# A change to a kernel

A Trainium2 kernel in raw Bass. Each change is traced through the code before it is run; then its result is given, and at the end why.

## The inputs

From the reference program:

~~~python
kernel_name = 'mk_xattn_ffn_d2_seqx_r8_4af030'
~~~

The reference program's inputs, by name, type and shape:

~~~text
x: float32 [64, 128, 128]
ctx_1024: float32 [64, 77, 128]
mask_BxS2_bk0: bool [64, 77]
L0_xattn_ln_x_w: float32 [128]
L0_xattn_ln_x_b: float32 [128]
L0_xattn_ln_l_w: float32 [128]
L0_xattn_ln_l_b: float32 [128]
L0_xattn_Wq: float32 [128, 512]
L0_xattn_Wkv: float32 [128, 1024]
L0_xattn_q_scale: float32 [64]
L0_xattn_k_scale: float32 [64]
L0_xattn_Wo: float32 [512, 128]
L0_xattn_ln_o_w: float32 [128]
L0_xattn_ln_o_b: float32 [128]
L0_ffn_weight_q: int8 [128, 128]
L0_ffn_weight_scale: float32 [128]
L0_ffn_bias: float32 [128]
L1_xattn_We: float32 [128, 128]
L1_xattn_W2: float32 [128, 128]
L1_ffn_Wr: float32 [8, 128]
L1_ffn_br: float32 [8]
L1_ffn_W1: float32 [8, 512, 128]
L1_ffn_b1: float32 [8, 512]
L1_ffn_W2: float32 [8, 128, 512]
L1_ffn_b2: float32 [8, 128]
~~~

## The kernel

This version passes the check below. Parts that the changes do not touch are left out, as marked.

~~~python
import math
from contextlib import ExitStack
import concourse.bass as bass
from concourse import mybir
F32 = mybir.dt.float32
F32R = mybir.dt.float32r
BF16 = mybir.dt.bfloat16
I32 = mybir.dt.int32
U32 = mybir.dt.uint32
I8 = mybir.dt.int8
U8 = mybir.dt.uint8
ALU = mybir.AluOpType
ACT = mybir.ActivationFunctionType
AX = mybir.AxisListType.X
P = 128
LN_EPS = 1e-5
L2_EPS = 1e-12
SIM_SCALE = 8.0
EXP_ROOM = 80.0
MASKED = -1e30
LN_LIFT = 20
LN2 = math.log(2.0)
VW = 96
Q_EPS = 1e-6
Q_MAX = 127.0
ROUND = 1.5 * 2.0 ** 23
G = 4
FILL = 20000.0
DEEP = 3
PAD_R = 3
TABLE_R = PAD_R + 3 + 3 + 1 + 6
def latent_attention(nc, x_res, ctx_res, ident, sorted_rows, x, ctx, mask, ln_x_w, ln_x_b, ln_l_w, ln_l_b, Wq, Wkv,
                     q_scale, k_scale, Wo, ln_o_w, ln_o_b, E, second):
    B, S, D = x.shape
    M = ctx.shape[1]
    DH = q_scale.shape[0]
    INNER = Wq.shape[1]
    H = INNER // DH
    PAIRS = H // 2
    assert S == P and D == P and INNER == PAIRS * P and 2 * DH == P
    with ExitStack() as stack:
        def sb(name, shape, dt=F32):
            return stack.enter_context(nc.sbuf_tensor(name, shape, dt))
        def sem(name):
            return stack.enter_context(nc.semaphore(name))
# ... lines 46 to 100 left out
        ps = stack.enter_context(nc.psum_tensor("ps", [P, 8, 512], F32))
# ... lines 102 to 160 left out
        N_W = 14 * 16
        SETUP_V, SETUP_G, FIRST_G = 14, 9, 7
        def rounds(run, eng):
            for j in range(-1, 5):
                run(j, j % 2)
            with eng.Fori(0, (B - 8) // 2) as turn:
                run(5 + 2 * turn, 1, True)
                run(6 + 2 * turn, 0, True)
            for j in range(B - 3, B + 2):
                run(j, j % 2)
        def has(b, inside):
            return inside or 0 <= b < B
        block = stack.enter_context(nc.Block())
        @block.sync
        def _(sp):
            for n, lot in enumerate(lots):
                sp.dma_start(x_res[:, lot, 0:D], x[lot].rearrange("b s d -> s b d")).then_inc(ld_lot[n], 16)
                sp.wait_ge(ctx_zeroed, n + 1)
                sp.dma_start(ctx_res[0:M, lot, :], ctx[lot].rearrange("b m d -> m b d")).then_inc(ld_lot[n], 16)
                if n == 0:
                    sp.dma_start(mask_raw[0:B, 0:M], mask).then_inc(ld_w, 16)
                    for col, v in enumerate((ln_l_w, ln_l_b, ln_x_w, ln_x_b)):
                        sp.dma_start(ln_cols[:, col:col + 1], v.rearrange("(p a) -> p a", a=1)).then_inc(ld_w, 16)
                sp.wait_ge(ld_lot[n], 32)
                sp.sem_inc(tokens_in, lot.stop - lot.start)
                if n == 0:
                    sp.dma_start(qs_b[:, :], q_scale.partition_broadcast(P)).then_inc(ld_w, 16)
                    sp.dma_start(ks_b[:, :], k_scale.partition_broadcast(P)).then_inc(ld_w, 16)
                    sp.dma_start(lno_w[:, :], ln_o_w.partition_broadcast(P)).then_inc(ld_w, 16)
                    sp.dma_start(lno_b[:, :], ln_o_b.partition_broadcast(P)).then_inc(ld_w, 16)
            for dst, src in second:
                sp.dma_start(dst, src, allow_slow_non_contiguous=True).then_inc(second_in, 16)
            sp.wait_ge(setup_v, SETUP_V)
            sp.dma_start(sorted_rows[sorted_rows.shape[0] - E * P:, :].rearrange("(t p) w -> p t w", p=P),
                         fill[:, :, :].to_broadcast([P, E, D + 3])).then_inc(fill_out, 16)
            sp.wait_ge(fill_out, 16)
            sp.wait_ge(second_in, 16 * len(second))
        @block.scalar
        def _(act):
# ... lines 200 to 207 left out
            def run(j, par, inside=False):
                if has(j, inside):
                    act.wait_ge(qkT_done, 3 * j + 1)
                    for half in (0, 1):
                        rows = slice(half * DH, (half + 1) * DH)
                        last = nc.scalar.activation(q_hi[rows, :, half, :],
                                                    ps_qk[rows, 0, :].rearrange("p (t q) -> p t q", q=P),
                                                    ACT.Copy, scale=scale_col[rows, 2:3])
                    last.then_inc(qhi_done, 1)
                    for kt in (0, 1):
                        act.wait_ge(qkT_done, 3 * j + 2 + kt)
                        nc.scalar.activation(k_hi[:, kt, :], ps_qk[:, 1 + kt, :], ACT.Copy).then_inc(khi_done, 1)
                if has(j + 1, inside):
                    act.wait_ge(xct_sb, j + 2)
                    nc.scalar.activation(xc_hi[:, 1 - par, :, :], xc_t[:, 1 - par, :, :], ACT.Copy).then_inc(hi_done, 1)
                if has(j, inside):
                    for kt in (0, 1):
                        act.wait_ge(v_done, 2 * j + kt + 1)
                        nc.scalar.activation(v_sb[:, par, kt, :, 0:DH], ps_v[kt].rearrange("p (h d) -> p h d", d=DH),
                                             ACT.Copy).then_inc(v_copied, 1)
                if has(j + 1, inside):
                    for n in range(3):
                        act.wait_ge(qk_done, 3 * j + 4 + n)
                        nc.scalar.activation(sq[:, n * INNER:(n + 1) * INNER], ps_qk[:, n, :],
                                             ACT.Square).then_inc(sq_done, 1)
                def exps(before, units):
                    for done, n in enumerate(units, before):
                        act.wait_ge(sim_done, 4 * j + done + 1)
                        nc.scalar.activation(prob[:, n // 2, n % 2 * INNER:(n % 2 + 1) * INNER], ps_s[n], ACT.Exp,
                                             bias=(mask_now[:, par:par + 1] if n > 1 else
                                                   neg_shift[:, 0:1])).then_inc(exp_done, 1)
                act.wait_ge(var_ready, j + 4)
                if has(j + 1, inside):
                    act.wait_ge(ss_done, j + 2)
                nc.scalar.activation(rs_ln[:, :], var_in[:, :], ACT.Ln, scale=float(2 ** LN_LIFT)).then_inc(ln_done, 1)
                act.wait_ge(ln_done, j + 4)
                nc.scalar.activation(rs_y0[:, :], rs_ln[:, :], ACT.Exp, scale=-0.5,
                                     bias=lift_bias[:, 0:1]).then_inc(y0_done, 1)
                if has(j, inside):
                    exps(0, (0,))
                if has(j - 1, inside):
                    act.wait_ge(onT_done, j)
                    nc.scalar.activation(o_t[:, :], ps_ot, ACT.Copy).then_inc(ot_done, 1)
                if has(j, inside):
                    exps(1, (1, 3, 2))
# ... lines 253 to 258 left out
        def _(pool):
# ... lines 260 to 276 left out
            def run(j, par, inside=False):
                if has(j + 1, inside):
                    pool.wait_ge(hi_done, j + 2)
                    nc.gpsimd.tensor_tensor(xc_lo[:, 1 - par, :, :], xc_t[:, 1 - par, :, :],
                                            xc_hi[:, 1 - par, :, :].bitcast(F32), ALU.subtract).then_inc(lo_done, 1)
                if has(j + 3, inside):
                    pool.wait_ge(xc_mv, j + 4)
                    nc.gpsimd.tensor_tensor(var_tmp[:, :], xc_stat[:, 1 - par, :, 1], var_mul[:, :],
                                            ALU.mult).then_inc(var_t, 1)
                    pool.wait_ge(var_t, j + 4)
                    last = nc.gpsimd.tensor_tensor(var_in[:, 24:26], var_tmp[:, :], var_add[:, 0:2], ALU.add)
                if has(j - 2, inside):
                    pool.wait_ge(o_mv, j - 1)
                    last = nc.gpsimd.tensor_tensor(var_in[:, 26:27], o_stat[:, par, 1:2], var_add[:, 2:3], ALU.add)
                last.then_inc(var_ready, 1)
                pool.wait_ge(y0_done, j + 4)
                nc.gpsimd.tensor_tensor(rs_t1[:, :], rs_y0[:, :], rs_y0[:, :], ALU.mult).then_inc(nwt, 1)
                nc.gpsimd.tensor_scalar(rs_t3[:, :], rs_y0[:, :], -0.5, None, ALU.mult).then_inc(nwt, 1)
                pool.wait_ge(nwt, 4 * (j + 3) + 1)
                nc.gpsimd.tensor_tensor(rs_t2[:, :], rs_t1[:, :], var_in[:, :], ALU.mult).then_inc(nwt, 1)
                pool.wait_ge(nwt, 4 * (j + 3) + 3)
                nc.gpsimd.tensor_tensor(rs_t4[:, :], rs_t2[:, :], three[:, :], ALU.subtract).then_inc(nwt, 1)
                pool.wait_ge(nwt, 4 * (j + 3) + 4)
                nc.gpsimd.tensor_tensor(rstd[:, par, :], rs_t4[:, :], rs_t3[:, :], ALU.mult).then_inc(rs_ready, 1)
                if has(j, inside):
                    if inside or j > 1:
                        pool.wait_ge(x1_done, j - 1)
                    nc.gpsimd.tensor_tensor(x_b[:, par, :], x_res[:, bass.ds(j, 1), 0:D].rearrange("p a d -> p (a d)"),
                                            lno_b[:, :], ALU.add).then_inc(xb_done, 1)
                if has(j + 1, inside):
                    nc.gpsimd.tensor_copy(mask_now[:, 1 - par:2 - par], mask_bias[:, bass.ds(j + 1, 1)]).then_inc(mask_set, 1)
                if not inside and 0 <= j < len(lots) - 2:
                    nc.gpsimd.memset(ctx_res[:, lots[j + 2], :], 0.0).then_inc(ctx_zeroed, 1)
# ... lines 310 to 317 left out
        def _(dve):
            def run(j, par, inside=False):
                if has(j + 1, inside):
# ... lines 321 to 323 left out
                    for n in (0, 1):
                        last = nc.vector.tensor_scalar(xc_t[:, 1 - par, n, :], ps_xc[:, n * P:(n + 1) * P],
                                                       ln_cols[:, 2 * n:2 * n + 1], ln_cols[:, 2 * n + 1:2 * n + 2],
                                                       ALU.mult, ALU.add)
                    last.then_inc(xct_sb, 1)
                if has(j, inside):
                    dve.wait_ge(qhi_done, j + 1)
                    for half in (0, 1):
                        rows = slice(half * DH, (half + 1) * DH)
                        last = nc.vector.scalar_tensor_tensor(q_lo[rows, :, half, :],
                                                              ps_qk[rows, 0, :].rearrange("p (t q) -> p t q", q=P),
                                                              scale_col[rows, 2:3], q_hi[rows, :, half, :].bitcast(F32),
                                                              ALU.mult, ALU.subtract)
                    last.then_inc(qlo_done, 1)
# ... lines 338 to 345 left out
                if has(j + 3, inside):
                    dve.wait_ge(tokens_in, j + 4)
                    for n, res in enumerate((x_res, ctx_res)):
                        last = nc.vector.bn_stats(bn6[:, n, :], res[:, bass.ds(j + 3, 1), 0:D].rearrange("p a d -> p (a d)"))
                    last.then_inc(xc_bn, 1)
                if has(j - 2, inside):
# ... lines 352 to 387 left out
                if has(j + 3, inside):
                    for n, res in enumerate((x_res, ctx_res)):
                        last = nc.vector.tensor_scalar(xc_hat[:, 1 - par, n, :],
                                                       res[:, bass.ds(j + 3, 1), 0:D].rearrange("p a d -> p (a d)"),
                                                       xc_stat[:, 1 - par, n, 0:1], rstd[:, par, 24 + n:25 + n],
                                                       ALU.subtract, ALU.mult)
                    last.then_inc(hat_ready, 1)
                if has(j - 2, inside):
                    dve.wait_ge(o_cent, j - 1)
                    nc.vector.scalar_tensor_tensor(x_res[:, bass.ds(j - 2, 1), 0:D].rearrange("p a d -> p (a d)"),
                                                   o_c[:, par, :], rstd[:, par, 26:27], x_b[:, par, :],
                                                   ALU.mult, ALU.add).then_inc(x1_done, 1)
            dve.wait_ge(setup_p, 6)
            for part in (q_hi, q_lo):
# ... lines 402 to 420 left out
            nc.vector.tensor_scalar(neg_shift[:, :], qk_max[:, :], -SIM_SCALE, EXP_ROOM, ALU.mult,
                                    ALU.add).then_inc(setup_v, 1)
            dve.wait_ge(setup_v, 11)
            nc.vector.tensor_scalar(neg_shift[:, :], neg_shift[:, :], 0.0, None, ALU.min).then_inc(setup_v, 1)
# ... lines 425 to 428 left out
            nc.vector.tensor_scalar(mask_bias[:, :], mask_bias[:, :], neg_shift[:, 0:1], None,
                                    ALU.add).then_inc(setup_v, 1)
            rounds(run, dve)
        @block.tensor
        def _(pe):
            def product(dst, tok_hi, tok_lo, w):
                nc.tensor.matmul(dst, tok_hi, w_hi[:, w:w + INNER], start=True, stop=False)
                nc.tensor.matmul(dst, tok_hi, w_lo[:, w:w + INNER], start=False, stop=False)
                return nc.tensor.matmul(dst, tok_lo, w_hi[:, w:w + INNER], start=False, stop=True)
# ... lines 438 to 527 left out
def tile_table(nc, dve, table, routed, E, T, PART):
    n_r = [0]
    def step(ins):
        ins.then_inc(routed, 1)
        n_r[0] += 1
        dve.wait_ge(routed, n_r[0])
    nc.vector.tensor_copy(table["iota_f"][:, :], table["iota_i"][:, :])
    step(nc.vector.tensor_copy(table["base_f"][:, :], table["base_i"][:, :]))
    step(nc.vector.tensor_tensor(table["pad_f"][:, :], table["base_f"][:, :], table["total"][:, :], ALU.add))
    step(nc.vector.tensor_copy(table["pad_i"][:, :], table["pad_f"][:, :]))
    assert n_r[0] == PAD_R
    step(nc.vector.tensor_scalar(table["ntile"][:, :], table["total"][:, :], 1.0 / P, (P - 1.0) / P - 0.5 + 0.5 / P, ALU.mult, ALU.add))
    step(nc.vector.tensor_scalar(table["ntile"][:, :], table["ntile"][:, :], ROUND, None, ALU.add))
    step(nc.vector.tensor_scalar(table["ntile"][:, :], table["ntile"][:, :], ROUND, None, ALU.subtract))
    end, k, n = table["ntile"][:, :], 1, 0
    while k < E:
        dst = table["tend"][:, n % 2, :]
        nc.vector.tensor_copy(dst[:, 0:k], end[:, 0:k])
        step(nc.vector.tensor_tensor(dst[:, k:], end[:, k:], end[:, 0:E - k], ALU.add))
        end, k, n = dst, 2 * k, n + 1
    step(nc.vector.tensor_scalar(table["skip"][:, :], table["ntile"][:, :], -float(P), float(PART), ALU.mult, ALU.add))
    wide = [P, T, E]
    step(nc.vector.tensor_tensor(table["ended"][:, :, :], table["iota_f"][:, :].unsqueeze(2).to_broadcast(wide),
# ... lines 551 to 553 left out
    step(nc.vector.reduce_sum(table["trow"][:, :], table["skipped"][:, :, :], AX))
    step(nc.vector.tensor_scalar(table["texp_i"][:, :], table["texp"][:, :], float(E - 1), None, ALU.min))
    step(nc.vector.scalar_tensor_tensor(table["trow_i"][:, :], table["iota_f"][:, :], float(P), table["trow"][:, :], ALU.mult, ALU.add))
    assert n_r[0] == TABLE_R
def part_rows(B):
    return B * P + P
def ffn_xattn_route(nc, x_res, ctx_res, ident, w1_all, w2_all, table, stage, idx, sent, padded, sorted_rows, wq_raw, we_raw, w2_raw,
                    wr_t, ws_b, bias_b, br_b, F1, b1, F2, b2):
    B = ctx_res.shape[1]
    D = ctx_res.shape[2]
    E, F = F1.shape[0], F1.shape[1]
    C = F // P
    XW = x_res.shape[2]
    PART = part_rows(B)
    NG = B // G
    L = 3 * G
    with ExitStack() as stack:
        def sb(name, shape, dt=F32):
            return stack.enter_context(nc.sbuf_tensor(name, shape, dt))
        def sem(name):
            return stack.enter_context(nc.semaphore(name))
# ... lines 575 to 595 left out
        before = sb("before", [P, E])
# ... lines 597 to 632 left out
        ps = stack.enter_context(nc.psum_tensor("ps2", [P, 7, 512], F32))
        ps_q = stack.enter_context(nc.psum_tensor("ps_q", [P, 1024], BF16))
# ... lines 635 to 649 left out
        FIRST = 6
        def rounds(run, eng):
            for j in range(FIRST):
                run(j, j % 2, j // 2)
            with eng.Fori(0, (NG - 2 - FIRST) // 2) as turn:
                run(FIRST + 2 * turn, 0, FIRST // 2 + turn, True)
                run(FIRST + 1 + 2 * turn, 1, FIRST // 2 + turn, True)
            for j in range(NG - 2, NG + 5):
                run(j, j % 2, j // 2)
        def has(g, inside):
            return inside or 0 <= g < NG
        def after(eng, name, g, inside):
            if inside or g >= 0:
                eng.wait_ge(s[name], (g if inside else min(g, NG - 1)) + 1)
        def grp(res, g, w=slice(0, D)):
            return res[:, bass.ds(G * g, G), w]
        def one(res, g, i):
            return res[:, bass.ds(G * g + i, 1), 0:D].rearrange("p a d -> p (a d)")
        SP_FILLS = (E + 2) // 2
        def fill_up(eng, experts):
            eng.wait_ge(s["routed"], PAD_R)
            for e in experts:
                row = eng.value_load(table["pad_i"][0:1, e:e + 1], min_val=0, max_val=(E - 1) * PART + B * P)
                eng.dma_start(sorted_rows[bass.ds(row, P), :], table["fill"][:, :]).then_inc(padded, 16)
        block = stack.enter_context(nc.Block())
        @block.sync
        def _(sp):
            for e in range(E):
                sp.dma_start(w1_all[:, e, F:F + C], b1[e].rearrange("(c p) -> p c", p=P),
                             allow_slow_non_contiguous=True).then_inc(s["b_in"], 16)
                sp.dma_start(w2_all[:, e, F:F + D], b2[e].partition_broadcast(P)).then_inc(s["b_in"], 16)
            for e in range(E):
                if e > 3:
                    sp.wait_ge(s["wT_done"], 2 * (e - 3))
                sp.dma_start(w1_raw[:, e % 4], F1[e].rearrange("(c p) d -> p c d", p=P)).then_inc(ld_raw[e % 4], 16)
                sp.dma_start(w2e_raw[:, e % 4], F2[e]).then_inc(ld_raw[e % 4], 16)
            sp.wait_ge(s["b_in"], 16 * 2 * E)
            fill_up(sp, range(SP_FILLS))
        @block.scalar
        def _(act):
            act.wait_ge(s["setup_t"], 1)
            nc.scalar.activation(wq_t[:, :], ps_ctx[:, 0, :], ACT.Copy).then_inc(s["setup_c"], 1)
            nc.scalar.activation(we_t[:, :], ps_ctx[:, 1, :], ACT.Copy).then_inc(s["setup_c"], 1)
            nc.scalar.activation(w2_t[:, :], ps_ctx[:, 2, :], ACT.Copy).then_inc(s["setup_c"], 1)
            act.wait_ge(s["setup_g"], 3)
            nc.scalar.preload_act_table_set("natural_log_exp_and_others")
            def run(j, par, half, inside=False):
                if has(j - 2, inside):
                    after(act, "sinv_done", j - 2, inside)
                    after(act, "v2_done", j - 2, inside)
                    for i in range(G):
                        last = nc.scalar.activation(v_s[:, i, :], ps_v[:, i, :], ACT.Copy, scale=sinv[:, i:i + 1])
                    last.then_inc(s["vs_done"], 1)
                if has(j, inside) or has(j - 1, inside) or has(j - 3, inside):
                    act.wait_ge(s["a_var"], j + 1)
                    nc.scalar.activation(g_ln[:, :], g_var[:, :], ACT.Ln, scale=float(2 ** LN_LIFT)).then_inc(s["a_ln"], 1)
                    act.wait_ge(s["a_ln"], j + 1)
                    nc.scalar.activation(g_y0[:, :], g_ln[:, :], ACT.Exp, scale=-0.5, bias=lift2[:, 0:1]).then_inc(s["a_y0"], 1)
                if has(j - 1, inside):
                    after(act, "ke_done", j - 1, inside)
                    after(act, "sc_done", j - 2, inside)
                    nc.scalar.activation(ke_t[:, :, :], ps_ke, ACT.Copy).then_inc(s["ke_copied"], 1)
                if has(j - 1, inside):
                    after(act, "tbT_done", j - 1, inside)
                    nc.scalar.activation(tb_t[:, :, :], ps_t, ACT.Copy).then_inc(s["tb_copied"], 1)
                if has(j, inside):
                    after(act, "qT_done", j, inside)
                    nc.scalar.activation(q_t[:, :, :], ps_qt, ACT.Copy).then_inc(s["qt_copied"], 1)
                if has(j - 1, inside):
                    after(act, "nmax_done", j - 1, inside)
                    for i in range(G):
                        last = nc.scalar.activation(probs[:, i, :], ps_s[:, i, :], ACT.Exp, bias=nmax[:, i:i + 1],
                                                    accum_out=ssum[:, i:i + 1])
                    last.then_inc(s["pr_done"], 1)
                if has(j - 3, inside):
                    after(act, "tcT_done", j - 3, inside)
                    nc.scalar.activation(tc_t[:, :, :], ps_t, ACT.Copy).then_inc(s["tc_copied"], 1)
                if has(j, inside):
                    after(act, "ctxT_done", j, inside)
                    after(act, "ke_done", j - 1, inside)
                    after(act, "v2_done", j - 1, inside)
                    nc.scalar.activation(ctx_t[:, :, :], ps_ctx, ACT.Copy).then_inc(s["ctx_copied"], 1)
                if not inside and j > NG:
                    for e in (2 * (j - NG - 1), 2 * (j - NG - 1) + 1):
                        act.wait_ge(s["wT_done"], 2 * e + 1)
                        nc.scalar.activation(w1_all[:, e, 0:F], ps[:, 3, :], ACT.Copy).then_inc(s["w_copied"], 1)
                        act.wait_ge(s["wT_done"], 2 * e + 2)
                        nc.scalar.activation(w2_all[:, e, 0:F], ps[:, 1, :], ACT.Copy).then_inc(s["w_copied"], 1)
            rounds(run, act)
            fill_up(act, range(SP_FILLS, E))
        @block.gpsimd
        def _(pool):
# ... lines 742 to 759 left out
            def run(j, par, half, inside=False):
                if has(j, inside) or has(j - 1, inside) or has(j - 3, inside):
                    pool.wait_ge(s["a_aggr"], j + 1)
                    nc.gpsimd.tensor_tensor(g_var[:, :], stat[:, par, :, 1], eps_t[:, :], ALU.add).then_inc(s["a_var"], 1)
                if has(j, inside) or has(j - 1, inside) or has(j - 3, inside):
                    pool.wait_ge(s["a_y0"], j + 1)
                    nc.gpsimd.tensor_tensor(g_y2[:, :], g_y0[:, :], g_y0[:, :], ALU.mult)
                    nc.gpsimd.tensor_scalar(g_half[:, :], g_y0[:, :], -0.5, None, ALU.mult).then_inc(s["a_n1"], 1)
                    pool.wait_ge(s["a_n1"], j + 1)
                    nc.gpsimd.tensor_tensor(g_vy[:, :], g_y2[:, :], g_var[:, :], ALU.mult).then_inc(s["a_n2"], 1)
                    pool.wait_ge(s["a_n2"], j + 1)
                    nc.gpsimd.tensor_tensor(g_r[:, :], g_vy[:, :], three2[:, :], ALU.subtract).then_inc(s["a_n3"], 1)
                    pool.wait_ge(s["a_n3"], j + 1)
                    nc.gpsimd.tensor_tensor(g_rstd[:, par, :], g_r[:, :], g_half[:, :], ALU.mult).then_inc(s["a_rs"], 1)
                if has(j - 3, inside):
                    if has(j - 5, inside):
                        after(pool, "staged", j - 5, inside)
                    pool.wait_ge(s["a_rs"], j + 1)
                    nc.gpsimd.tensor_tensor(c_cent[:, :, :], grp(x_res, j - 3),
                                            stat[:, par, 2 * G:L, 0:1].to_broadcast([P, G, D]), ALU.subtract).then_inc(s["cc_done"], 1)
                    after(pool, "cc_done", j - 3, inside)
                    nc.gpsimd.tensor_tensor(t_c[:, :, :], c_cent[:, :, :],
                                            g_rstd[:, par, 2 * G:L].unsqueeze(2).to_broadcast([P, G, D]), ALU.mult).then_inc(s["tc_done"], 1)
                if has(j, inside):
                    after(pool, "ctxT_done", j - 1, inside)
                    nc.gpsimd.tensor_tensor(xb[:, :, :], grp(x_res, j),
                                            bias_b[:, :].unsqueeze(1).to_broadcast([P, G, D]), ALU.add).then_inc(s["xb2_done"], 1)
                if has(j + 1, inside):
                    nc.gpsimd.tensor_copy(ctx_now[:, 1 - par, :, :], grp(ctx_res, j + 1)).then_inc(s["ctx_taken"], 1)
                if has(j - 5, inside):
                    if not has(j - 3, inside):
                        after(pool, "staged", j - 5, inside)
                    for i in range(G):
                        nc.gpsimd.indirect_dma_start(
                            out=sorted_rows, out_offset=bass.IndirectOffsetOnAxis(ap=idx[:, 1 - par, i:i + 1], axis=0),
                            in_=stage[:, 1 - par, i, :], in_offset=None).then_inc(sent[1 - par], 16)
            rounds(run, pool)
        @block.vector
        def _(dve):
# ... lines 799 to 805 left out
            def run(j, par, half, inside=False):
# ... lines 807 to 822 left out
                            last = nc.vector.bn_aggr(stat[:, par, n * G + i, :], bn[:, n * G + i, :])
                    last.then_inc(s["a_aggr"], 1)
                if has(j - 4, inside):
                    after(dve, "lg_done", j - 4, inside)
                    bias_all = br_b[:, :].unsqueeze(1).to_broadcast([P, G, E])
                    nc.vector.tensor_tensor(lg[:, :, :], ps_lg.rearrange("p (g e) -> p g e", e=E), bias_all,
                                            ALU.add).then_inc(s["lg_copied"], 1)
                    after(dve, "lg_copied", j - 4, inside)
                    nc.vector.reduce_max(lmax[:, :], lg[:, :, :], AX).then_inc(s["lmax_done"], 1)
                    after(dve, "lmax_done", j - 4, inside)
                    nc.vector.tensor_tensor(cand[:, :, :], lg[:, :, :], lmax[:, :].unsqueeze(2).to_broadcast([P, G, E]),
                                            ALU.is_ge).then_inc(s["ge_done"], 1)
                if has(j - 4, inside):
                    after(dve, "ge_done", j - 4, inside)
                    nc.vector.tensor_tensor(cand[:, :, :], cand[:, :, :], rev_f[:, :].unsqueeze(1).to_broadcast([P, G, E]),
                                            ALU.mult).then_inc(s["cand_done"], 1)
                    after(dve, "cand_done", j - 4, inside)
                    nc.vector.reduce_max(cmax[:, :], cand[:, :, :], AX).then_inc(s["cmax_done"], 1)
                    after(dve, "cmax_done", j - 4, inside)
                    nc.vector.tensor_tensor(onehot[:, :, :], cand[:, :, :],
                                            cmax[:, :].unsqueeze(2).to_broadcast([P, G, E]),
                                            ALU.is_equal).then_inc(s["oh_done"], 1)
                if live:
                    dve.wait_ge(s["a_rs"], j + 1)
                if has(j - 1, inside):
                    for i in range(G):
                        last = nc.vector.tensor_scalar(t_b[:, i, :], one(x_res, j - 1, i), stat[:, par, G + i, 0:1],
                                                       g_rstd[:, par, G + i:G + i + 1], ALU.subtract, ALU.mult)
                    last.then_inc(s["tb_done"], 1)
                if has(j, inside):
                    for i in range(G):
                        last = nc.vector.tensor_scalar(t_a[:, i, :], one(x_res, j, i), stat[:, par, i, 0:1],
                                                       g_rstd[:, par, i:i + 1], ALU.subtract, ALU.mult)
                    last.then_inc(s["ta_done"], 1)
                    after(dve, "ta_done", j, inside)
                    nc.vector.tensor_reduce(amax[:, :], t_a[:, :, :], AX, ALU.max, apply_absolute_value=True).then_inc(s["amax_done"], 1)
                if has(j - 2, inside):
                    after(dve, "out_done", j - 2, inside)
                    nc.vector.tensor_tensor(grp(x_res, j - 2), grp(x_res, j - 2), ps_o, ALU.add).then_inc(s["x3_done"], 1)
                if has(j, inside):
                    after(dve, "amax_done", j, inside)
                    nc.vector.tensor_scalar(q_step[:, :], amax[:, :], Q_EPS, 1.0 / Q_MAX, ALU.max, ALU.mult).then_inc(s["step_done"], 1)
                if has(j - 4, inside):
                    after(dve, "rank_done", j - 4, inside)
                    nc.vector.tensor_tensor(place[:, :, :], ps_rank.rearrange("p (g e) -> p g e", e=E),
                                            part_f[:, :].unsqueeze(1).to_broadcast([P, G, E]), ALU.add).then_inc(s["place_done"], 1)
                    nc.vector.reduce_sum(gsum[:, :], onehot[:, :, :].rearrange("p g e -> p e g"), AX).then_inc(s["gsum_done"], 1)
                if has(j, inside):
                    after(dve, "step_done", j, inside)
                    nc.vector.reciprocal(q_inv[:, :], q_step[:, :]).then_inc(s["inv_done"], 1)
                if has(j - 4, inside):
                    after(dve, "gsum_done", j - 4, inside)
                    nc.vector.tensor_tensor(own[:, :, :], place[:, :, :], onehot[:, :, :], ALU.mult).then_inc(s["own_done"], 1)
                    nc.vector.tensor_tensor(before[:, :], before[:, :], gsum[:, :], ALU.add).then_inc(s["before_done"], 1)
                if has(j - 3, inside):
                    nc.vector.tensor_copy(grp(x_res, j - 3, slice(D, D + 1)), stat[:, par, 2 * G:L, 0:1])
                    nc.vector.tensor_copy(grp(x_res, j - 3, slice(D + 1, D + 2)),
                                          g_rstd[:, par, 2 * G:L].unsqueeze(2)).then_inc(s["cols_done"], 1)
                if has(j, inside):
                    after(dve, "inv_done", j, inside)
                    for i in range(G):
                        last = nc.vector.tensor_scalar(q_round[:, i, :], t_a[:, i, :], q_inv[:, i:i + 1], ROUND,
                                                       ALU.mult, ALU.add)
                    last.then_inc(s["q1_done"], 1)
                if has(j - 4, inside):
                    after(dve, "own_done", j - 4, inside)
                    nc.vector.reduce_sum(slot[:, :], own[:, :, :], AX).then_inc(s["slot_done"], 1)
                if has(j, inside):
                    after(dve, "q1_done", j, inside)
                    nc.vector.tensor_scalar(q_bf[:, :, :], q_round[:, :, :], ROUND, Q_MAX, ALU.subtract,
                                            ALU.min).then_inc(s["q2_done"], 1)
                if has(j - 1, inside):
                    after(dve, "sc_done", j - 1, inside)
                    nc.vector.tensor_reduce(nmax[:, :], ps_s, AX, ALU.max, negate=True).then_inc(s["nmax_done"], 1)
                if has(j - 4, inside):
                    after(dve, "slot_done", j - 4, inside)
                    if inside or j > 5:
                        dve.wait_ge(sent[par], 16 * G * (half - 2))
                    nc.vector.tensor_copy(idx[:, par, :], slot[:, :])
                    nc.vector.tensor_copy(stage[:, par, :, :], grp(x_res, j - 4, slice(0, XW))).then_inc(s["staged"], 1)
                if has(j, inside):
                    after(dve, "acc_done", j, inside)
                    for i in range(G):
                        last = nc.vector.scalar_tensor_tensor(y_a[:, i, :], ps_acc[:, i, :], q_step[:, i:i + 1],
                                                              ws_b[:, :], ALU.mult, ALU.mult)
                    last.then_inc(s["ya_done"], 1)
                    after(dve, "ya_done", j, inside)
                    after(dve, "xb2_done", j, inside)
                    nc.vector.tensor_tensor(grp(x_res, j), y_a[:, :, :], xb[:, :, :], ALU.add).then_inc(s["x2_done"], 1)
            rounds(run, dve)
            dve.wait_ge(s["tot_done"], 1)
            nc.vector.tensor_copy(table["total"][:, :], ps[:, 0, 0:E])
            tile_table(nc, dve, table, s["routed"], E, table["texp"].shape[1], PART)
        @block.tensor
        def _(pe):
            pe.wait_ge(s["setup_v"], 2)
            nc.tensor.transpose(ps_ctx[:, 0, :], wq_f[:, :], ident[:, :])
            nc.tensor.transpose(ps_ctx[:, 1, :], we_raw[:, :], ident[:, :])
            nc.tensor.transpose(ps_ctx[:, 2, :], w2_raw[:, :], ident[:, :]).then_inc(s["setup_t"], 1)
            pe.wait_ge(s["setup_c"], 3)
            def run(j, par, half, inside=False):
                if has(j - 2, inside):
                    after(pe, "vs_done", j - 2, inside)
                    for i in range(G):
                        last = nc.tensor.matmul(ps_o[:, i, :], probs[:, i, :], v_s[:, i, :], start=True, stop=True)
                    last.then_inc(s["out_done"], 1)
                if has(j - 1, inside):
                    after(pe, "tb_done", j - 1, inside)
                    for i in range(G):
                        last = nc.tensor.transpose(ps_t[:, i, :], t_b[:, i, :], ident[:, :])
                    last.then_inc(s["tbT_done"], 1)
                if has(j - 4, inside):
                    after(pe, "oh_done", j - 4, inside)
                    nc.tensor.matmul(ps_rank, upper[:, :], onehot[:, :, :].rearrange("p g e -> p (g e)"),
                                     start=True, stop=False)
                    for i in range(G - 1):
                        nc.tensor.matmul(ps_rank[:, (i + 1) * E:], ones_pp[:, :],
                                         onehot[:, i:i + 1, :].to_broadcast([P, G - 1 - i, E]), start=False, stop=False)
                    nc.tensor.matmul(ps_rank, ones_pp[:, :], before[:, :].unsqueeze(1).to_broadcast([P, G, E]),
                                     start=False, stop=True).then_inc(s["rank_done"], 1)
                if has(j - 1, inside):
                    after(pe, "ke_copied", j - 1, inside)
                    after(pe, "tb_copied", j - 1, inside)
                    after(pe, "pr_done", j - 2, inside)
                    for i in range(G):
                        last = nc.tensor.matmul(ps_s[:, i, :], ke_t[:, i, :], tb_t[:, i, :], start=True, stop=True)
                    last.then_inc(s["sc_done"], 1)
                if has(j, inside):
                    after(pe, "q2_done", j, inside)
                    after(pe, "place_done", j - 4, inside)
                    for i in range(G):
                        last = nc.tensor.transpose(ps_qt[:, i, :], q_bf[:, i, :], ident_bf[:, :])
                    last.then_inc(s["qT_done"], 1)
                if has(j, inside):
                    after(pe, "qt_copied", j, inside)
                    for i in range(G):
                        last = nc.tensor.matmul(ps_acc[:, i, :], q_t[:, i, :], wq_t[:, :], start=True, stop=True)
                    last.then_inc(s["acc_done"], 1)
                if has(j - 3, inside):
                    after(pe, "tc_done", j - 3, inside)
                    for i in range(G):
                        last = nc.tensor.transpose(ps_t[:, i, :], t_c[:, i, :], ident[:, :])
                    last.then_inc(s["tcT_done"], 1)
                if has(j - 1, inside):
                    after(pe, "vs_done", j - 2, inside)
                    for i in range(G):
                        last = nc.tensor.matmul(ps_v[:, i, :], ctx_t[:, i, :], w2_t[:, :], start=True, stop=True)
                    last.then_inc(s["v2_done"], 1)
                if has(j, inside):
                    after(pe, "ctx_taken", j, inside)
                    after(pe, "ctx_copied", j - 1, inside)
                    for i in range(G):
                        last = nc.tensor.transpose(ps_ctx[:, i, :], ctx_now[:, par, i, :], ident[:, :])
                    last.then_inc(s["ctxT_done"], 1)
                if has(j - 3, inside):
                    after(pe, "tc_copied", j - 3, inside)
                    after(pe, "place_done", j - 4, inside)
                    for i in range(G):
                        last = nc.tensor.matmul(ps_lg[:, i * E:(i + 1) * E], tc_t[:, i, :], wr_t[:, :],
                                                start=True, stop=True)
                    last.then_inc(s["lg_done"], 1)
                if has(j, inside):
                    after(pe, "ctx_copied", j, inside)
                    after(pe, "ke_copied", j - 1, inside)
                    nc.tensor.matmul(ps[:, 1, :], we_t[:, :], ctx_t[:, :, :].rearrange("p g m -> p (g m)"),
                                     start=True, stop=True).then_inc(s["ke_done"], 1)
                if not inside and j == NG + 4:
                    after(pe, "before_done", NG - 1, False)
                    nc.tensor.matmul(ps[:, 0, 0:E], ones_pp[:, :], before[:, :], start=True,
                                     stop=True).then_inc(s["tot_done"], 1)
                if not inside and j > NG:
                    for e in (2 * (j - NG - 1), 2 * (j - NG - 1) + 1):
                        pe.wait_ge(ld_raw[e % 4], 32 * (e // 4 + 1))
                        for half_n, (raw, bank) in enumerate(((w1_raw[:, e % 4].rearrange("p c d -> p (c d)"), 3),
                                                              (w2e_raw[:, e % 4, :], 1))):
                            if 2 * e + half_n > 1:
                                pe.wait_ge(s["w_copied"], 2 * e + half_n - 1)
                            for c in range(C):
                                last = nc.tensor.transpose(ps[:, bank, c * P:(c + 1) * P], raw[:, c * P:(c + 1) * P],
                                                           ident[:, :])
                            last.then_inc(s["wT_done"], 1)
            rounds(run, pe)
def experts_program(nc, B, T, F, ident, w1_all, w2_all, table, sent, padded, sorted_rows, out):
    E, D = w1_all.shape[1], out.shape[2]
    XW = sorted_rows.shape[1]
    PART = part_rows(B)
    C = F // P
    TOK = B * P
    W1C = F + C
    W2C = F + D
    assert T % DEEP == 0
    out_rows = out.rearrange("b s d -> (b s) d")
    texp_i, trow_i = table["texp_i"], table["trow_i"]
    with ExitStack() as stack:
        def sb(name, shape, dt=F32):
            return stack.enter_context(nc.sbuf_tensor(name, shape, dt))
        def sem(name):
            return stack.enter_context(nc.semaphore(name))
        rows = sb("rows", [P, T, XW])
        w1_now = sb("w1_now", [P, 2, W1C])
        w2_now = sb("w2_now", [P, 2, W2C])
        t_now = sb("t_now", [P, 2, D])
        t_t = sb("t_t", [P, 2, P])
        h_t = sb("h_t", [P, 2, C, P])
        xb2 = sb("xb2", [P, 2, D])
        o_now = sb("o_now", [P, 2, D])
        o_idx = sb("o_idx", [P, 2, 1], U32)
        ps = stack.enter_context(nc.psum_tensor("ps3", [P, 8, 512], F32))
        ps_h = (ps[:, 0, :], ps[:, 1, :])
        ps_t = (ps[:, 2, 0:P], ps[:, 3, 0:P])
        ps_y = (ps[:, 4, 0:P], ps[:, 5, 0:P])
        names = ("rows_in", "w1_set", "w2_set", "t_set", "T_done", "t_copied",
                 "h_done", "relu_done", "y_done", "xb_set", "fin", "out_sent0", "out_sent1")
        s = {n: sem("e_" + n) for n in names}
        ld = [sem(f"e_ld{n}") for n in range(DEEP)]
        FIRST = 4
        def rounds(run, eng):
            for j in range(-2, FIRST):
                run(j, j % 2, j // 2)
            with eng.Fori(0, (T - 2 - FIRST) // 2) as turn:
                run(FIRST + 2 * turn, 0, FIRST // 2 + turn, True)
                run(FIRST + 1 + 2 * turn, 1, FIRST // 2 + turn, True)
            for j in range(T - 2, T + 1):
                run(j, j % 2, j // 2)
        def has(k, inside):
            return inside or 0 <= k < T
        def after(eng, name, k, inside, n=1):
            if inside or k >= 0:
                eng.wait_ge(s[name], (k + 1) * n)
        def flat(ap):
            return ap.rearrange("p a d -> p (a d)")
        block = stack.enter_context(nc.Block())
        @block.sync
        def _(sp):
            sp.wait_ge(padded, 16 * E)
            for half in (0, 1):
                sp.wait_ge(sent[half], 8 * B)
            def load(i, n):
                row = sp.value_load(trow_i[0:1, bass.ds(i, 1)], min_val=0, max_val=E * PART + (E - 1) * P)
                sp.dma_start(rows[:, bass.ds(i, 1), :].rearrange("p a w -> p (a w)"),
                             sorted_rows[bass.ds(row, P), :]).then_inc(ld[n], 16)
            for n in range(DEEP):
                load(n, n)
            with sp.Fori(1, T // DEEP) as turn:
                for n in range(DEEP):
                    sp.wait_ge(ld[n], 16 * turn)
                    sp.sem_inc(s["rows_in"], 1)
                    load(DEEP * turn + n, n)
            for n in range(DEEP):
                sp.wait_ge(ld[n], 16 * (T // DEEP))
                sp.sem_inc(s["rows_in"], 1)
            sp.wait_ge(s["out_sent0"], 8 * T)
            sp.wait_ge(s["out_sent1"], 8 * T)
        @block.scalar
        def _(act):
            def run(j, par, half, inside=False):
                if has(j + 1, inside):
                    after(act, "T_done", j + 1, inside)
                    nc.scalar.activation(t_t[:, 1 - par, :], ps_t[1 - par], ACT.Copy).then_inc(s["t_copied"], 1)
                if has(j, inside):
                    after(act, "h_done", j, inside)
                    for c in range(C):
                        last = nc.scalar.activation(h_t[:, par, c, :], ps_h[par][:, c * P:(c + 1) * P], ACT.Relu,
                                                    bias=w1_now[:, par, F + c:F + c + 1])
                    last.then_inc(s["relu_done"], 1)
            rounds(run, act)
        @block.gpsimd
        def _(pool):
            def run(j, par, half, inside=False):
                if has(j - 1, inside):
                    after(pool, "fin", j - 1, inside)
                if has(j, inside):
                    if not has(j - 1, inside):
                        pool.wait_ge(s["rows_in"], 1)
                    after(pool, "w2_set", j, inside)
                    nc.gpsimd.tensor_tensor(xb2[:, par, :], flat(rows[:, bass.ds(j, 1), 0:D]), w2_now[:, par, F:W2C],
                                            ALU.add).then_inc(s["xb_set"], 1)
                if has(j - 1, inside):
                    nc.gpsimd.indirect_dma_start(
                        out=out_rows, out_offset=bass.IndirectOffsetOnAxis(ap=o_idx[:, 1 - par, :], axis=0),
                        in_=o_now[:, 1 - par, :], in_offset=None, bounds_check=TOK - 1,
                        oob_is_err=False).then_inc(s[f"out_sent{1 - par}"], 16)
            rounds(run, pool)
        @block.vector
        def _(dve):
            def run(j, par, half, inside=False):
                if has(j + 1, inside):
                    e = dve.value_load(texp_i[0:1, bass.ds(j + 1, 1)], min_val=0, max_val=E - 1)
                    after(dve, "relu_done", j - 1, inside)
                    nc.vector.tensor_copy(w1_now[:, 1 - par, :], flat(w1_all[:, bass.ds(e, 1), :])).then_inc(s["w1_set"], 1)
                if has(j + 2, inside):
                    after(dve, "rows_in", j + 2, inside)
                    after(dve, "T_done", j, inside)
                    row = rows[:, bass.ds(j + 2, 1), :]
                    nc.vector.tensor_scalar(t_now[:, par, :], flat(row[:, :, 0:D]), flat(row[:, :, D:D + 1]),
                                            flat(row[:, :, D + 1:D + 2]), ALU.subtract, ALU.mult).then_inc(s["t_set"], 1)
                if has(j - 1, inside):
                    if inside or j > 2:
                        dve.wait_ge(s[f"out_sent{1 - par}"], 16 * (half - 1 + par))
                    after(dve, "xb_set", j - 1, inside)
                    after(dve, "y_done", j - 1, inside)
                    nc.vector.tensor_copy(o_idx[:, 1 - par, :], flat(rows[:, bass.ds(j - 1, 1), D + 2:D + 3]))
                    nc.vector.tensor_tensor(o_now[:, 1 - par, :], ps_y[1 - par], xb2[:, 1 - par, :],
                                            ALU.add).then_inc(s["fin"], 1)
                if has(j + 1, inside):
                    nc.vector.tensor_copy(w2_now[:, 1 - par, :], flat(w2_all[:, bass.ds(e, 1), :])).then_inc(s["w2_set"], 1)
            rounds(run, dve)
        @block.tensor
        def _(pe):
            def run(j, par, half, inside=False):
                if has(j + 1, inside):
                    after(pe, "t_set", j + 1, inside)
                    nc.tensor.transpose(ps_t[1 - par], t_now[:, 1 - par, :], ident[:, :]).then_inc(s["T_done"], 1)
                if has(j, inside):
                    after(pe, "t_copied", j, inside)
                    after(pe, "w1_set", j, inside)
                    for c in range(C):
                        last = nc.tensor.matmul(ps_h[par][:, c * P:(c + 1) * P], w1_now[:, par, c * P:(c + 1) * P],
                                                t_t[:, par, :], start=True, stop=True)
                    last.then_inc(s["h_done"], 1)
                if has(j - 1, inside):
                    after(pe, "relu_done", j - 1, inside)
                    after(pe, "w2_set", j - 1, inside)
                    for c in range(C):
                        last = nc.tensor.matmul(ps_y[1 - par], h_t[:, 1 - par, c, :],
                                                w2_now[:, 1 - par, c * P:(c + 1) * P], start=c == 0, stop=c == C - 1)
                    last.then_inc(s["y_done"], 1)
            rounds(run, pe)
def layers(nc, x, ctx, mask, ln_x_w, ln_x_b, ln_l_w, ln_l_b, Wq, Wkv, q_scale, k_scale, Wo, ln_o_w, ln_o_b,
           weight_q, weight_scale, bias, We, W2, Wr, br, F1, b1, F2, b2, out):
    B, S, D = x.shape
    M = ctx.shape[1]
    E = Wr.shape[0]
    mask = mask.bitcast(U8).rearrange("(b m) -> b m", m=M)
    weight_q = weight_q.bitcast(I8).rearrange("(o i) -> o i", i=D)
    tiles = -(-(B * S // P + E - 1) // DEEP) * DEEP
    sorted_rows = nc.dram_tensor("sorted_rows", (E * part_rows(B) + E * P, D + 3), F32, kind="Internal").ap()
    F = F1.shape[1]
    with ExitStack() as stack:
        def sb(name, shape):
            return stack.enter_context(nc.sbuf_tensor(name, shape, F32))
        x_res = sb("x_res", [P, B, D + 3])
        ctx_res = sb("ctx_res", [P, B, D])
        ident = sb("ident", [P, P])
        wq_raw = stack.enter_context(nc.sbuf_tensor("wq_raw", [P, D], I8))
        we_raw = sb("we_raw", [P, D])
        w2_raw = sb("w2_raw", [P, D])
        wr_t = sb("wr_t", [P, E])
        ws_b = sb("ws_b", [P, D])
        bias_b = sb("bias_b", [P, D])
        br_b = sb("br_b", [P, E])
        second = ((wq_raw[:, :], weight_q), (we_raw[:, :], We), (w2_raw[:, :], W2),
                  (wr_t[:, :], Wr.rearrange("e d -> d e")), (ws_b[:, :], weight_scale.partition_broadcast(P)),
                  (bias_b[:, :], bias.partition_broadcast(P)), (br_b[:, :], br.partition_broadcast(P)))
        latent_attention(nc, x_res, ctx_res, ident, sorted_rows, x, ctx, mask, ln_x_w, ln_x_b, ln_l_w, ln_l_b,
                         Wq, Wkv, q_scale, k_scale, Wo, ln_o_w, ln_o_b, E, second)
        w1_all = sb("w1_all", [P, E, F + F // P])
        w2_all = sb("w2_all", [P, E, F + D])
        shapes = dict(total=[E], iota_f=[tiles], base_f=[E], ntile=[E], tend=[2, E], skip=[E], pad_f=[E],
                      ended=[tiles, E], skipped=[tiles, E], texp=[tiles], trow=[tiles], fill=[D + 3])
        table = {name: sb("table_" + name, [P] + shape) for name, shape in shapes.items()}
        for name, size in (("iota_i", tiles), ("base_i", E), ("pad_i", E), ("texp_i", tiles), ("trow_i", tiles)):
            table[name] = stack.enter_context(nc.sbuf_tensor("table_" + name, [P, size], I32))
        stage = sb("stage", [P, 2, G, D + 3])
        idx = stack.enter_context(nc.sbuf_tensor("idx", [P, 2, G], U32))
        sent = [stack.enter_context(nc.semaphore(f"sent{n}")) for n in range(2)]
        padded = stack.enter_context(nc.semaphore("padded"))
        ffn_xattn_route(nc, x_res, ctx_res, ident, w1_all, w2_all, table, stage, idx, sent, padded, sorted_rows, wq_raw,
                        we_raw, w2_raw, wr_t, ws_b, bias_b, br_b, F1, b1, F2, b2)
        experts_program(nc, B, tiles, F, ident, w1_all, w2_all, table, sent, padded, sorted_rows, out)
INPUTS = ['x', 'ctx_1024', 'mask_BxS2_bk0', 'L0_xattn_ln_x_w', 'L0_xattn_ln_x_b', 'L0_xattn_ln_l_w', 'L0_xattn_ln_l_b',
          'L0_xattn_Wq', 'L0_xattn_Wkv', 'L0_xattn_q_scale', 'L0_xattn_k_scale', 'L0_xattn_Wo', 'L0_xattn_ln_o_w',
          'L0_xattn_ln_o_b', 'L0_ffn_weight_q', 'L0_ffn_weight_scale', 'L0_ffn_bias', 'L1_xattn_We', 'L1_xattn_W2',
          'L1_ffn_Wr', 'L1_ffn_br', 'L1_ffn_W1', 'L1_ffn_b1', 'L1_ffn_W2', 'L1_ffn_b2']
def kernel(**inputs):
    import numpy as np
    import concourse.bacc as bacc
    from concourse.bass_utils import run_bass_kernel_spmd
    nc = bacc.Bacc("TRN2", target_bir_lowering=False, num_devices=1)
    arrays, args = {}, []
    for name in INPUTS:
        a = np.ascontiguousarray(inputs[name])
        if a.dtype.itemsize == 1:
            a = a.reshape(-1).view(np.int32)
        arrays[f"in_{name}_dram"] = a
        args.append(nc.dram_tensor(f"in_{name}_dram", a.shape, mybir.dt.from_np(a.dtype), kind="ExternalInput").ap())
    out = nc.dram_tensor("out_dram", arrays["in_x_dram"].shape, F32, kind="ExternalOutput").ap()
    layers(nc, *args, out)
    r = run_bass_kernel_spmd(nc, [arrays], core_ids=[0])
    return r.results[0]["out_dram"]
~~~

## The check

Each version is built for the chip and then run in the instruction-level simulator with its race detector on. The run must end, and the outputs must be finite and agree with the reference within bounds. A version can fail by a data race, a semaphore race, a deadlock, NaN or inf, wrong values, a read of memory that it has not written, or a refusal by the build. The simulator fills memory that was never written with NaN and refuses most reads of bytes that still belong to an earlier tile.

## Change 1, to the kernel above

~~~diff
--- before.py
+++ after.py
@@ -1020,7 +1020,6 @@
             return stack.enter_context(nc.semaphore(name))
         rows = sb("rows", [P, T, XW])
         w1_now = sb("w1_now", [P, 2, W1C])
-        w2_now = sb("w2_now", [P, 2, W2C])
         t_now = sb("t_now", [P, 2, D])
         t_t = sb("t_t", [P, 2, P])
         h_t = sb("h_t", [P, 2, C, P])
@@ -1031,7 +1030,7 @@
         ps_h = (ps[:, 0, :], ps[:, 1, :])
         ps_t = (ps[:, 2, 0:P], ps[:, 3, 0:P])
         ps_y = (ps[:, 4, 0:P], ps[:, 5, 0:P])
-        names = ("rows_in", "w1_set", "w2_set", "t_set", "T_done", "t_copied",
+        names = ("rows_in", "w1_set", "t_set", "T_done", "t_copied",
                  "h_done", "relu_done", "y_done", "xb_set", "fin", "out_sent0", "out_sent1")
         s = {n: sem("e_" + n) for n in names}
         ld = [sem(f"e_ld{n}") for n in range(DEEP)]
@@ -1094,9 +1093,9 @@
                 if has(j, inside):
                     if not has(j - 1, inside):
                         pool.wait_ge(s["rows_in"], 1)
-                    after(pool, "w2_set", j, inside)
-                    nc.gpsimd.tensor_tensor(xb2[:, par, :], flat(rows[:, bass.ds(j, 1), 0:D]), w2_now[:, par, F:W2C],
-                                            ALU.add).then_inc(s["xb_set"], 1)
+                    e = pool.value_load(texp_i[0:1, bass.ds(j, 1)], min_val=0, max_val=E - 1)
+                    nc.gpsimd.tensor_tensor(xb2[:, par, :], flat(rows[:, bass.ds(j, 1), 0:D]),
+                                            flat(w2_all[:, bass.ds(e, 1), F:W2C]), ALU.add).then_inc(s["xb_set"], 1)
                 if has(j - 1, inside):
                     nc.gpsimd.indirect_dma_start(
                         out=out_rows, out_offset=bass.IndirectOffsetOnAxis(ap=o_idx[:, 1 - par, :], axis=0),
@@ -1124,12 +1123,12 @@
                     nc.vector.tensor_copy(o_idx[:, 1 - par, :], flat(rows[:, bass.ds(j - 1, 1), D + 2:D + 3]))
                     nc.vector.tensor_tensor(o_now[:, 1 - par, :], ps_y[1 - par], xb2[:, 1 - par, :],
                                             ALU.add).then_inc(s["fin"], 1)
-                if has(j + 1, inside):
-                    nc.vector.tensor_copy(w2_now[:, 1 - par, :], flat(w2_all[:, bass.ds(e, 1), :])).then_inc(s["w2_set"], 1)
             rounds(run, dve)
         @block.tensor
         def _(pe):
             def run(j, par, half, inside=False):
+                if has(j - 1, inside):
+                    e = pe.value_load(texp_i[0:1, bass.ds(j - 1, 1)], min_val=0, max_val=E - 1)
                 if has(j + 1, inside):
                     after(pe, "t_set", j + 1, inside)
                     nc.tensor.transpose(ps_t[1 - par], t_now[:, 1 - par, :], ident[:, :]).then_inc(s["T_done"], 1)
@@ -1142,10 +1141,10 @@
                     last.then_inc(s["h_done"], 1)
                 if has(j - 1, inside):
                     after(pe, "relu_done", j - 1, inside)
-                    after(pe, "w2_set", j - 1, inside)
+                    after(pe, "fin", j - 3, inside)
                     for c in range(C):
                         last = nc.tensor.matmul(ps_y[1 - par], h_t[:, 1 - par, c, :],
-                                                w2_now[:, 1 - par, c * P:(c + 1) * P], start=c == 0, stop=c == C - 1)
+                                                flat(w2_all[:, bass.ds(e, 1), c * P:(c + 1) * P]), start=c == 0, stop=c == C - 1)
                     last.then_inc(s["y_done"], 1)
             rounds(run, pe)
 def layers(nc, x, ctx, mask, ln_x_w, ln_x_b, ln_l_w, ln_l_b, Wq, Wkv, q_scale, k_scale, Wo, ln_o_w, ln_o_b,
~~~

### Trace

1. The diff, hunk by hunk:
   - The SBUF buffer `w2_now` ([P, 2, W2C]) is dropped.
   - Semaphore name `w2_set` is dropped.
   - Pool: the wait on `w2_set` goes. A `value_load` of `texp_i[0:1, j]` is added, and `xb2` reads `w2_all[:, e, F:W2C]` directly.
   - DVE: the copy into `w2_now`, with its `w2_set` increment, is removed.
   - PE: a `value_load` of `texp_i[0:1, j-1]` is added at the top of each trip.
   - PE: the wait on `w2_set` for j-1 becomes `after(pe, "fin", j - 3, inside)`, and the moving operand becomes `w2_all[:, e, c*P:(c+1)*P]` for `ps_y[1 - par]` (banks 4 and 5).

2. Leftover names. `w2_now` was used by the Pool add, the DVE copy and the PE matmul; all three are changed. `w2_set` had one increment and two waits; all are gone. `W2C` is still defined and used by Pool. On DVE, `e` is still loaded before the `w1_now` copy. On PE, `e` is set under `has(j - 1, inside)` and used under the same condition; on Pool both lines sit in the `has(j, inside)` block. Every use has its definition in the same trip.

3. Who writes the new sources before the first read? `w2_all[:, e, 0:F]` is written by ACT in the routing block (`nc.scalar.activation(w2_all[:, e, 0:F], ps[:, 1, :], ...)`), and `w2_all[:, e, F:F + D]` by SP DMAs from `b2`, which SP awaits with `sp.wait_ge(s["b_in"], 16 * 2 * E)`. `texp_i` is written by `tile_table` on DVE. All belong to the earlier `nc.Block`. Do Pool and PE start only after it? The previous DVE copy of `w2_all` had no direct wait on the semaphores of ACT's writes or the SP DMAs. SP's `value_load(trow_i...)` waits only on `padded` and `sent`. PE's `ps3` banks also overlay earlier PSUM. The program's ordering there is the boundary between blocks, which applies to all engines alike. The new readers lie on the later side, and nothing in this block writes `w2_all` or `texp_i`, so neither can be overwritten under a read.

4. Pool, what the removed `w2_set` wait covered. It covered three things: the `w2_now` data (now gone), the arrival of `rows[j]`, and the reuse of `xb2[par]`.
   - Rows, j = 0: `has(-1)` is false, so Pool waits `rows_in` >= 1. SP increments that only after `ld[0]` reaches 16. Row tile 0 is in.
   - Rows, j = 1: Pool first waits `fin` >= 1. DVE issues fin(0) in its trip 1, after `after(dve, "rows_in", 3)`, which is `rows_in` >= 4. Tile 1 has landed.
   - Middle, j = 10: `fin` >= 10 is fin(9), from DVE trip 10, after `rows_in` >= 13.
   - Last, j = T-1: `fin` >= T-1 is from DVE trip T-1. DVE had waited `rows_in` >= T in trip T-3. Covered.
   - Is `rows_in` itself exact? SP raises it one tile at a time after that tile's slot semaphore reaches its total, and each slot has one load in flight. It is exact.

5. `xb2[par]` for tile j overwrites what fin(j-2) read. Pool's `fin` >= j is stronger than the required fin(j-2) >= j-1. For j = 0 and 1 each half is new. DVE's read of `xb2` still waits `xb_set`, unchanged.

6. PE, what the removed wait covered. `w2_set` >= j came from DVE trip j-2, after fin(j-3). It covered `w2_now` and, silently, the reuse of `ps_y[1 - par]`. Does the new wait restore the latter? y(j-1) writes bank 4 + (1-par); the previous user of that bank is tile j-3, read by DVE at `o_now ... ps_y[1 - par]`, incrementing `fin`. `after(..., j - 3)` waits `fin` >= j-2.
   - j = 1: y(0), bank 4, k = -2, no wait; first use.
   - j = 2: y(1), bank 5, k = -1, no wait; first use.
   - j = 3: y(2), bank 4, `fin` >= 1, meaning fin(0) has read bank 4.
   - j = 4, first looped trip: y(3), bank 5, `fin` >= 2; fin(1) has read it.
   - j = T: y(T-1) waits `fin` >= T-2, which is fin(T-3). The threshold never exceeds the T increments.
   The increment rides on the DVE read itself, so it signals completion. This was the most likely place for a PSUM collision, and the printed wait closes it.

7. Did `w2_set` also guard other PE accesses? `ps_t[1 - par]` for j+1 needs ACT's copy of j-1: PE waited `t_copied` >= j in trip j-1. `ps_h[par]` for j needs relu(j-2): PE waited `relu_done` >= j-1 in trip j-1. `w1_now[par]` is guarded by `w1_set`. `h_t[1 - par]` is guarded by `relu_done`; ACT's overwrite for j+1 waits `h_done` of j+1, and those matmuls follow y(j-1) on PE. The Trainium skill's TensorE page states that MATMULs start and complete in program order, so the overwrite follows y(j-1).

8. Does the new wait form a cycle? PE trip j needs fin(j-3), from DVE trip j-2. That trip needs y_done(j-3), from PE trip j-2, and `xb_set` of j-3, from Pool trip j-3, which needs fin(j-4). `out_sent` follows earlier fins. All point backwards. With j = 3: fin(0) needs y(0) from PE trip 1 and xb(0) from Pool trip 0; neither needs PE trip 3.

9. DVE after removal. Trip j's fin pair is now followed by trip j+1's `w1_now` copy, which shares no bytes with `o_now` or `o_idx`. The last DVE work is fin(T-1), awaited by Pool; SP then awaits both `out_sent` totals.

10. Operand legality. Pool adds SBUF to SBUF into SBUF, with no PSUM. The PE moving operand is fp32, [128, 128], from SBUF, partitions from dim 0, with its innermost 128 elements contiguous. The element offset e*W2C + c*P keeps 4-byte alignment. With e <= E-1 and c*P + P <= F it stays inside the row. A register-held start for a PE operand does not appear elsewhere in the printed code; the Trainium skill describes register-held offsets for other engines and gives no ban for PE. SP and DVE already use `value_load`. Whether PE has any limit on it cannot be read from these lines.

11. Values. Pool's tile j uses expert `texp_i[j]` for the bias; PE's tile j-1 uses `texp_i[j-1]` for the weights, matching `h_t[1 - par]`. In the loop, j = FIRST + 2*turn and its successor give indices 3 + 2*turn and 4 + 2*turn, agreeing with the halves used. The matmul order and `start`/`stop` flags are kept, so the sums are the same.

12. Weighing. No printed fault remains. The riskiest access is PE writing `ps_y[1 - par]` without the old copy's back-pressure; `after(pe, "fin", j - 3, inside)` closes it. The residual doubt is the register-addressed moving operand and `value_load` on PE. The forecast is a pass.

Verdict before the run: it passes the check (chance of passing: 82 in 100).

### Result

The version passed the check. It also gave the right result on a Trainium2 chip.

## Why change 1 passed

A near version failed with a data race:

~~~text
PsumBankConflict: PSUM bank conflict (core 0): PE WRITE(ps3) and the earlier DVE READ(ps3) both use PSUM bank 5, partitions 0-31, and nothing orders them: the earlier instruction is DVE instruction #3060 and engine PE is only synchronized with DVE instructions through #3058.
Prior Instruction I-5974 : DVE TensorTensor out=[dt.float32@o_now_set+128:[[256, 128], [1, 128]]] in=[dt.float32@ps3_set+2560:[[4096, 128], [1, 128]], dt.float32@xb2_set+128:[[256, 128], [1, 128]]] op=AluOpType.add  update:S[e_fin]++1
[cut]
~~~

From that version to this one:

~~~diff
--- before.py
+++ after.py
@@ -1142,4 +1142,5 @@
                 if has(j - 1, inside):
                     after(pe, "relu_done", j - 1, inside)
+                    after(pe, "fin", j - 3, inside)
                     for c in range(C):
                         last = nc.tensor.matmul(ps_y[1 - par], h_t[:, 1 - par, c, :],
~~~

The easiest place to break is PE's reuse of `ps_y[1 - par]` (banks 4 and 5). The removed `w2_set` wait also held PE until DVE had read the bank's previous tile; `after(pe, "fin", j - 3, inside)` now does so, and its increment sits on the reading `tensor_tensor` itself.

The near version lacks only that line. On most trips other waits cover the reuse: `t_set` for tile j+1 and `w1_set` for tile j both come from DVE trip j-1, after fin(j-3) of trip j-2. In trip T both vanish. PE's last DVE wait is then `w1_set` for tile T-1, set in DVE trip T-2 ahead of that trip's fin(T-3), which y(T-1) must follow.

The message fits: the DVE read starts at `ps3_set+2560`, and 2560 / 512 is bank 5. The read is #3060, and PE is synchronized through #3058, likely the `w1_now` copy, with the `o_idx` copy between. That the pair is tiles T-3 and T-1 is an inference from the code. The deciding rule comes from the message and the PSUM page: two engines must not be in one bank and quadrant unordered. The page puts that race on silicon as an error; the near version on a chip is not run.

The trace in hindsight. The forecast was right, and step 6 decided it, with the correct threshold: y(T-1) waits `fin` >= T-2, which is fin(T-3). It did not notice that `t_set` and `w1_set` already order every trip but T, so the new line matters only there.

Step 9 is false at the tail: "Trip j's fin pair is now followed by trip j+1's `w1_now` copy". That copy needs `has(j + 2)`, so after trips T-2 and T-1 the next DVE work is another `o_idx`/`o_now` pair. Its conclusion stands.

Step 3 rested on the block boundary as a barrier, an assumption about the builder. The pass and the chip run settle step 10's doubt: `value_load` on PE and a register-addressed moving operand work here.

To carry over. When a staging copy and its semaphore are removed, list which PSUM bank reuses that wait also ordered, and test the last trips, where the guards `has(j, inside)` and `has(j + 1, inside)` switch off the other waits that cover the middle.
